# A change to a kernel

A Trainium2 kernel in raw Bass. Each change is traced through the code before it is run; then its result is given, and at the end why.

## The inputs

From the reference program:

~~~python
kernel_name = 'mk_macaron_d2_jaxref_r8_44bf91'
~~~

The reference program's inputs, by name, type and shape:

~~~text
L0_attn_x: float32 [8, 512, 128]
L0_attn_qkv_w: float32 [384, 128]
L0_attn_proj_w: float32 [128, 128]
L0_attn_alpha_log: float32 [16]
L0_attn_beta_log: float32 [16]
L0_ffn_router_w: float32 [8, 128]
L0_ffn_w1_all: float32 [8, 128, 128]
L0_ffn_w2_all: float32 [8, 128, 128]
L1_attn_in_proj_weight: float32 [384, 128]
L1_attn_in_proj_bias: float32 [384]
L1_attn_out_proj_weight: float32 [128, 128]
L1_attn_out_proj_bias: float32 [128]
L1_ffn_w_gate: float32 [352, 128]
L1_ffn_w_up: float32 [352, 128]
L1_ffn_w_down: float32 [128, 352]
~~~

## The kernel

This version passes the check below. Parts that the changes do not touch are left out, as marked.

~~~python
import concourse.bass as bass
import concourse.mybir as mybir
from contextlib import ExitStack
F32 = mybir.dt.float32
U32 = mybir.dt.uint32
ACT = mybir.ActivationFunctionType
ALU = mybir.AluOpType
AX = mybir.AxisListType.X
P = 128
B, T, C = 8, 512, 128
TPB = T // P
NT = B * TPB
GROUPS = B
# ... lines 14 to 25 left out
def ds(start, size):
    return bass.ds(start, size)
class Chain:
# ... lines 29 to 32 left out
    def add(self, ins):
        ins.then_inc(self.sem, 1)
        self.k += 1
        return self.k
    def need(self, k):
        self.eng.wait_ge(self.sem, self.base + k)
    def settle(self):
        self.need(self.k)
    def link(self, ins):
        self.add(ins)
        self.settle()
def macaron(nc, x, qkv_w, proj_w, alpha_log, beta_log, router_w, w1, w2,
            in_w, in_b, out_w, out_b, w_gate, w_up, w_down, out):
    with ExitStack() as ctx:
        def sb(name, shape, dt=F32):
            return ctx.enter_context(nc.sbuf_tensor(name, shape, dt))
        def sem(name):
            return ctx.enter_context(nc.semaphore(name))
        x_sb = sb("x_sb", [P, NT, C])
        ident = sb("ident", [P, P])
        causal = sb("causal", [P, CH])
        headsel = sb("headsel", [P, HQ])
        blockdiag = sb("blockdiag", [P, P])
# ... lines 56 to 62 stand in the diff
        rraw = sb("rraw", [E, C])
        fraw = sb("fraw", [P, 6 * P + FK])
        wT = sb("wT", [P, 8, P])
        rT = sb("rT", [P, E])
        w1_sb = sb("w1_sb", [P, E, P])
        w2_sb = sb("w2_sb", [P, E, C])
        gateT = sb("gateT", [P, FK])
# ... lines 70 to 76 stand in the diff
        meanvar = sb("meanvar", [P, 8, 2])
        vareps = sb("vareps", [P, 8])
        rstd = sb("rstd", [P, 8])
        negmean = sb("negmean", [P, 8])
        shift = sb("shift", [P, 8])
        xn = sb("xn", [P, 8, C])
        xnT = sb("xnT", [P, 8 * P])
        relu_h = sb("relu_h", [P, 2, T])
        sq_h = sb("sq_h", [P, 2, T])
        logits = sb("logits", [P, TPB, E])
        diff = sb("diff", [P, TPB, E, E])
        rank = sb("rank", [P, TPB, E])
        top = sb("top", [P, TPB])
        ex = sb("ex", [P, TPB, E])
        exs = sb("exs", [P, TPB, E])
        den = sb("den", [P, TPB])
        gates = sb("gates", [P, TPB, E])
        shared = sb("shared", [P, 12288])
        def part(start, n, pattern, **dims):
            return shared[:, start:start + n].rearrange(pattern, **dims)
        phi_q = sb("phi_q", [P, T])
        phi_k = sb("phi_k", [P, T])
        q_bd = part(0, 4096, "p (s h t) -> p s h t", s=2, h=HQ)
        k_tok = sb("k_tok", [P, TPB, C])
        v_tok = sb("v_tok", [P, 2, TPB, C])
# ... lines 102 to 105 left out
        qT = part(0, 1024, "p (b t) -> p b t", b=B)
        kT = part(1024, 1024, "p (b t) -> p b t", b=B)
        v_att = part(2048, 1024, "p (b f) -> p b f", b=B)
        sc = part(3072, 1024, "p (b a h) -> p b a h", b=B, a=B)
        prod = part(4096, 8192, "p (s a f) -> p s a f", s=B, a=B)
        turned = sb("turned", [P, B, P])
        red = sb("red", [P, B, H])
        rec = sb("rec", [P, B, H])
        ffn_work = sb("ffn_work", [P, 5 * TPB * FI + 2 * TPB * C + 128])
# ... lines 115 to 119 left out
        fq_x = fq_bufs("fq_x", 5 * TPB * FI, TPB * C)
# ... lines 121 to 125 left out
        def bank(k, *dims):
            n = 1
            for d in dims:
                n *= d
            v = ps[:, k, 0:n]
            if len(dims) == 2:
                v = v.rearrange("p (a b) -> p a b", a=dims[0])
            if len(dims) == 3:
                v = v.rearrange("p (a b c) -> p a b c", a=dims[0], b=dims[1])
            return v
        s_ident, s_const = sem("s_ident"), sem("s_const")
        s_x0, s_x, s_w, s_fw, s_w12 = sem("s_x0"), sem("s_x"), sem("s_w"), sem("s_fw"), sem("s_w12")
        s_head, s_par = sem("s_head"), sem("s_par")
        s_prep_pe, s_prep_act, s_prep_dve = sem("s_prep_pe"), sem("s_prep_act"), sem("s_prep_dve")
        s_fv, s_fm, s_fq = sem("s_fv"), sem("s_fm"), sem("s_fq")
        s_prep_pool, s_fraw0 = sem("s_prep_pool"), sem("s_fraw0")
        s_out = sem("s_out")
        s_passed_dve, s_passed_pe, s_passed_pool = sem("s_passed_dve"), sem("s_passed_pe"), sem("s_passed_pool")
        PHASES = ["moe_a", "linatt", "moe_b", "ffn_a", "att", "ffn_b"]
        NAMES = ["dve_chain", "pool_chain", "var_ready", "rstd_ready", "xn_ready",
                 "tr_done", "xnT_ready", "x_done"]
        MORE = {
            "moe": ["logits_done", "sub_ready", "exp_ready", "up_done", "relu_done", "sq_ready", "down_done",
                    "out_free"],
            "linatt": ["qk_done", "phi_ready", "qbd_ready", "qall_zero", "qall_ready", "kv_done", "ktok_ready",
                       "vtok_ready",
                       "state_done", "state_masked", "prefix_ready", "score_done", "probs_ready",
# ... lines 153 to 159 stand in the diff
        }
        S = {ph: {n: sem(f"{ph}_{n}") for n in NAMES + MORE[ph.split("_")[0]]} for ph in PHASES}
        wqkvT, projT, inT, woT = wT[:, 0:3, :], wT[:, 3, :], wT[:, 4:7, :], wT[:, 7, :]
        def tile_b(i, j):
# ... lines 164 to 169 stand in the diff
            return type(i) is not int or i < n
        def linatt_bodies(eng, body):
            body(0, 0)
            with eng.Fori(0, (GROUPS - 4) // 2) as pair:
                body(2 * pair + 1, 1)
                body(2 * pair + 2, 0)
            for i in range(GROUPS - 3, GROUPS):
                body(i, i % 2)
        block = ctx.enter_context(nc.Block())
        @block.sync
        def _(sp_q):
            sp_q.dma_start(x_sb[:, 0:TPB, :], x[0, :, :].rearrange("(c p) f -> p c f", p=P)).then_inc(s_x0, 16)
            sp_q.dma_start(rraw[:, :], router_w).then_inc(s_w, 16)
            sp_q.dma_start(wraw[:, 0:3, :], qkv_w.rearrange("(k p) f -> p k f", p=P)).then_inc(s_w, 16)
            sp_q.dma_start(wraw[:, 3, :], proj_w).then_inc(s_w, 16)
            sp_q.dma_start(wraw[:, 4:7, :], in_w.rearrange("(k p) f -> p k f", p=P)).then_inc(s_w, 16)
            sp_q.dma_start(wraw[:, 7, :], out_w).then_inc(s_w, 16)
            for b in range(1, B):
                sp_q.dma_start(x_sb[:, TPB * b:TPB * b + TPB, :],
                               x[b, :, :].rearrange("(c p) f -> p c f", p=P)).then_inc(s_x, 16)
# ... lines 190 to 197 left out
            with sp_q.Fori(0, GROUPS) as i:
                sp_q.wait_ge(last["x_done"], i + 1)
                sp_q.dma_start(out[ds(i, 1), :, :].rearrange("a (c p) f -> p (a c) f", p=P),
# ... lines 201 to 203 left out
        def _(pool):
            prep = Chain(pool, s_prep_pool)
            one = prep.link
            one(nc.gpsimd.memset(ident[:, :], 0.0))
            one(nc.gpsimd.memset(minus_half[:, :], -0.5))
            one(nc.gpsimd.affine_select(out=ident[:, :], in_=ident[:, :], compare_op=ALU.not_equal, fill=1.0,
                                        base=0, pattern=[[-1, P]], channel_multiplier=1))
            pool.sem_inc(s_ident, 1)
            nc.gpsimd.memset(fraw[:, :], 0.0).then_inc(s_fraw0, 1)
            def ln_group(s, i, n):
                pool.wait_ge(s["var_ready"], i + 1)
                pool.sem_inc(s_passed_pool, 1)
                nc.gpsimd.tensor_scalar(vareps[:, 0:n], meanvar[:, 0:n, 1], LN_EPS, None,
                                        ALU.add).then_inc(s["pool_chain"], 1)
                nc.gpsimd.tensor_scalar(negmean[:, 0:n], meanvar[:, 0:n, 0], -1.0, None,
                                        ALU.mult).then_inc(s["pool_chain"], 1)
                pool.wait_ge(s["pool_chain"], 3 * i + 2)
                nc.gpsimd.tensor_tensor(rstd[:, 0:n], vareps[:, 0:n], minus_half[:, 0:n],
                                        ALU.pow).then_inc(s["pool_chain"], 1)
                pool.wait_ge(s["pool_chain"], 3 * i + 3)
                nc.gpsimd.tensor_tensor(shift[:, 0:n], negmean[:, 0:n], rstd[:, 0:n],
                                        ALU.mult).then_inc(s["rstd_ready"], 1)
            ln_group(S["moe_a"], 0, TPB)
            one(nc.gpsimd.memset(blockdiag[:, :], 1.0))
            one(nc.gpsimd.memset(causal[:, :], 1.0))
# ... lines 229 to 235 stand in the diff
            one(nc.gpsimd.affine_select(out=tiebreak[:, :, :], in_=tiebreak[:, :, :], compare_op=ALU.is_ge, fill=0.5,
                                    base=0, pattern=[[-1, E], [1, E]], channel_multiplier=0))
            for c in range(NCH):
                v = causal[CH * c:CH * c + CH, :]
                one(nc.gpsimd.affine_select(out=v, in_=v, compare_op=ALU.is_ge, fill=0.0, base=0,
                                        pattern=[[1, CH]], channel_multiplier=-1))
                v = headsel[CH * c:CH * c + CH, :]
                one(nc.gpsimd.affine_select(out=v, in_=v, compare_op=ALU.is_ge, fill=0.0, base=0,
                                        pattern=[[-HD, HQ]], channel_multiplier=1))
            bd = blockdiag[:, :].rearrange("p (h d) -> p h d", d=HD)
            one(nc.gpsimd.affine_select(out=bd, in_=bd, compare_op=ALU.is_ge, fill=0.0, base=0,
                                    pattern=[[-HD, H], [0, HD]], channel_multiplier=1))
            one(nc.gpsimd.affine_select(out=bd, in_=bd, compare_op=ALU.is_ge, fill=0.0, base=HD - 1,
                                    pattern=[[HD, H], [0, HD]], channel_multiplier=-1))
            for c in range(NCH):
                v = headsel[CH * c:CH * c + CH, :]
                one(nc.gpsimd.affine_select(out=v, in_=v, compare_op=ALU.is_ge, fill=0.0, base=HD - 1,
                                        pattern=[[HD, HQ]], channel_multiplier=-1))
            pool.sem_inc(s_const, 1)
            def linatt_prefix(s, i, side):
                st = state[:, side, :, :, :].rearrange("p j c f -> p (j c) f")
                pool.wait_ge(s["state_masked"], 4 * i + 4)
                for k in range(1, TPB * NCH - 1):
                    nc.gpsimd.tensor_tensor(st[:, k, :], st[:, k, :], st[:, k - 1, :],
                                            ALU.add).then_inc(s["prefix_ready"], 1)
                    pool.wait_ge(s["prefix_ready"], i * (TPB * NCH - 2) + k)
            for ph in PHASES:
                s = S[ph]
                if ph == "linatt":
                    nc.gpsimd.memset(q_all, 0.0).then_inc(s["qall_zero"], 1)
                    ln_group(s, 0, TPB)
                    ln_group(s, 1, TPB)
                    linatt_prefix(s, 0, 0)
                    with pool.Fori(0, GROUPS // 2 - 1) as pair:
                        i = 2 * pair
                        ln_group(s, i + 2, TPB)
                        linatt_prefix(s, i + 1, 1)
                        ln_group(s, i + 3, TPB)
# ... lines 274 to 281 stand in the diff
        @block.scalar
        def _(act):
            act.dma_start(head_par[:, 0:1], alpha_log.rearrange("(h a) -> h a", a=1).to_broadcast([H, HD])
                          .rearrange("h (d a) -> h d a", a=1)).then_inc(s_head, 16)
            act.dma_start(head_par[:, 1:2], beta_log.rearrange("(h a) -> h a", a=1).to_broadcast([H, HD])
                          .rearrange("h (d a) -> h d a", a=1)).then_inc(s_head, 16)
            act.dma_start(w1_sb[:, :, :], w1.rearrange("e c f -> c e f")).then_inc(s_w12, 16)
            act.dma_start(w2_sb[:, :, :], w2.rearrange("e f c -> f e c")).then_inc(s_w12, 16)
# ... lines 290 to 296 stand in the diff
            nc.scalar.activation(sp[:, 1, :], sp[:, 0, :], ACT.Exp, scale=-1.0).then_inc(s_prep_act, 1)
            act.wait_ge(s_prep_act, 2)
            nc.scalar.activation(sp[:, 2, :], sp[:, 1, :], ACT.Ln, bias=1.0).then_inc(s_prep_act, 1)
            def magnitude(v, m):
                return nc.scalar.activation(m, v, ACT.Abs, scale=2.0 ** 22)
            act.wait_ge(s_prep_pe, 1)
            nc.scalar.activation(rT[:, :], bank(0, E), ACT.Copy).then_inc(s_prep_act, 1)
            act.wait_ge(s_prep_pe, 2)
            nc.scalar.activation(wT[:, 0:4, :], bank(1, 4, P), ACT.Copy).then_inc(s_prep_act, 1)
            act.wait_ge(s_prep_pe, 3)
            nc.scalar.activation(wT[:, 4:7, :].rearrange("p a (h d) -> p a h d", d=HD),
                                 bank(2, 3 * P).rearrange("p (h a d) -> p a h d", a=3, d=HD), ACT.Copy)
            nc.scalar.activation(wT[:, 7, :], bank(2, 4, P)[:, 3, :], ACT.Copy).then_inc(s_prep_act, 1)
            def fp4_weights_out():
                act.wait_ge(s_prep_pe, 4)
                nc.scalar.activation(gateT[:, :], bank(3, FK), ACT.Copy).then_inc(s_prep_act, 1)
                act.wait_ge(s_prep_pe, 5)
                nc.scalar.activation(upT[:, :], bank(4, FK), ACT.Copy).then_inc(s_prep_act, 1)
                act.wait_ge(s_prep_pe, 6)
                nc.scalar.activation(downT[:, :, :], bank(5, 3, P), ACT.Copy).then_inc(s_prep_act, 1)
                act.wait_ge(s_const, 1)
                nc.scalar.activation(headcols[:, H:2 * H], blockdiag[:, :].rearrange("p (h d) -> p h d", d=HD)[:, :, 0],
                                     ACT.Copy).then_inc(s_prep_act, 1)
            def normalise(s, i, n, tile, begin=0, into=0):
# ... lines 321 to 324 left out
                if n != TPB // 2:
                    a.then_inc(s["xn_ready"], 1)
# ... lines 327 to 329 left out
            def moe(s, nxt, first):
# ... lines 331 to 333 left out
                def body(i, more, side):
                    for e in range(E):
# ... lines 336 to 352 left out
                        if e == 6 and not more and first:
                            evac_xnT(nxt, 0)
                if first:
                    normalise(s, 0, TPB, tile_b)
                    evac_xnT(s, 0)
                with act.Fori(0, GROUPS // 2 - 1) as pair:
# ... lines 359 to 363 left out
            def linatt(s, nxt):
                def front(i, side):
                    act.wait_ge(s["kv_done"], 2 * i + 2)
                    nc.scalar.activation(v_tok[:, side, :, :], bank(0, TPB, C), ACT.Copy).then_inc(s["vtok_ready"], 1)
# ... lines 368 to 397 left out
            def att(s):
# ... lines 399 to 419 left out
                def scores_half(i, k):
                    act.wait_ge(s["score_done"], 2 * i + k + 1)
                    nc.scalar.activation(turned[:, 4 * k:4 * k + 4, :], bank(6 + k, 4, P),
                                         ACT.Copy).then_inc(s["scT_ready"], 1)
                def ctx_half(i, k):
                    act.wait_ge(s["ctx_done"], B * i + 4 * k + 4 + B)
                    nc.scalar.activation(turned[:, 4 * k:4 * k + 4, :], bank(6 + k, 4, P), ACT.Identity,
                                         bias=in_b_col[:, 2:3]).then_inc(s["ctxT_ready"], 1)
                def ahead(i):
                    act.wait_ge(s["tr_done"], 2 * i)
                    normalise(s, i, B, tile_t)
# ... lines 431 to 445 left out
                act.wait_ge(s_par, 64)
                normalise(s, 0, B, tile_t)
# ... lines 448 to 452 left out
                with act.Fori(0, TPB - 2) as i:
# ... lines 454 to 456 left out
            def ffn(s, first):
# ... lines 458 to 490 left out
                if not first:
# ... lines 492 to 499 left out
                with act.Fori(0, GROUPS - 2) as i:
# ... lines 501 to 503 left out
            moe(S["moe_a"], S["linatt"], True)
            linatt(S["linatt"], S["moe_b"])
            moe(S["moe_b"], S["ffn_a"], False)
            fp4_weights_out()
            ffn(S["ffn_a"], True)
            att(S["att"])
            ffn(S["ffn_b"], False)
        @block.vector
        def _(dve):
# ... lines 513 to 515 left out
            class Fp4:
# ... lines 517 to 523 left out
                def wide(self, a):
                    return a.unsqueeze(2).to_broadcast([P, self.nblk, BLK])
                def largest(self):
                    self.t = self.ch.add(nc.vector.tensor_reduce(self.mx, self.src3, AX, ALU.max,
                                                                 apply_absolute_value=True))
                def scales(self):
                    self.ch.need(self.t)
                    self.ch.add(nc.vector.tensor_scalar(self.sl, self.mx, -1.0 / 6.0, -1e-12, ALU.mult, ALU.min))
                    self.t = self.ch.add(nc.vector.tensor_scalar(self.rs, self.mx, (1.0 + 2.0 ** -22) / 6.0, 1e-12,
                                                                 ALU.mult, ALU.max))
                def inverse(self):
                    self.ch.need(self.t)
                    self.t = self.ch.add(nc.vector.reciprocal(self.rs, self.rs))
# ... lines 537 to 540 left out
                def snap(self):
                    dve.wait_ge(self.sized, self.nth)
                    self.t = self.ch.add(nc.vector.scalar_tensor_tensor(self.v, self.m, MAGIC, self.v, ALU.max, ALU.add))
                def unbias(self):
                    self.ch.need(self.t)
                    self.t = self.ch.add(nc.vector.scalar_tensor_tensor(self.v, self.m, MAGIC, self.v, ALU.max,
# ... lines 547 to 551 left out
            prep.add(nc.vector.tensor_scalar(sp[:, 3, :], head_par[:, :], 0.0, None, ALU.max))
            w4 = Fp4(prep, fq_h, fraw[:, :], blocks(fraw[:, :]), blocks(fraw[:, :]), s_fv, s_fm, 1, s_fq)
            def denominator_base():
                dve.wait_ge(s_prep_act, 3)
                prep.link(nc.vector.tensor_tensor(sp[:, 4, :], sp[:, 3, :], sp[:, 2, :], ALU.add))
                prep.link(nc.vector.tensor_scalar(sp[:, 5, :], sp[:, 4, :], 1e-6, None, ALU.add))
# ... lines 558 to 560 left out
            def denominator_part(k):
                tokens = slice(P * k, P * k + P)
                prep.link(nc.vector.reciprocal(pos[:, tokens], pos[:, tokens]))
                for hh in range(HQ):
                    prep.add(nc.vector.tensor_scalar(rden[:, hh, tokens], pos[:, tokens], headsel[:, hh:hh + 1], None,
                                                     ALU.mult))
            def ln_sums(ch, i, tiles, tile):
                for j in tiles:
                    ch.add(nc.vector.bn_stats(stats[:, j, :], tile(i, j)))
            def ln_moments(s, ch, n):
                ch.settle()
                dve.sem_inc(s_passed_dve, 1)
                for j in range(n):
                    ch.add(nc.vector.bn_aggr(meanvar[:, j, :], stats[:, j, :]))
                ch.settle()
                dve.sem_inc(s["var_ready"], 1)
# ... lines 577 to 579 left out
            def moe(s, nxt, first):
                ch = Chain(dve, s["dve_chain"])
                def gating(i, between):
                    tb = tiebreak[:, :, :].rearrange("p a b -> p (a b)").unsqueeze(1).to_broadcast([P, TPB, E * E])
                    df = diff[:, :, :, :].rearrange("p j a b -> p j (a b)")
                    dve.wait_ge(s["logits_done"], i + 1)
                    copied = ch.add(nc.vector.tensor_copy(logits[:, :, :], bank(1, TPB, E)))
                    between(0)
                    ch.need(copied)
                    ch.add(nc.vector.tensor_reduce(top[:, :], logits[:, :, :], AX, ALU.max))
                    for j in range(TPB):
                        l = logits[:, j, :]
                        compared = ch.add(nc.vector.tensor_tensor(diff[:, j, :, :], l.unsqueeze(1).to_broadcast([P, E, E]),
                                                                  l.unsqueeze(2).to_broadcast([P, E, E]), ALU.subtract))
                    between(1)
                    ch.need(compared)
                    nc.vector.tensor_tensor(ex[:, :, :], logits[:, :, :],
                                            top[:, :].unsqueeze(2).to_broadcast([P, TPB, E]),
                                            ALU.subtract).then_inc(s["sub_ready"], 1)
                    lifted = ch.add(nc.vector.scalar_tensor_tensor(df, df, TIE, tb, ALU.mult, ALU.add))
                    between(2)
                    ch.need(lifted)
                    ahead = ch.add(nc.vector.tensor_scalar(df, df, 0.0, None, ALU.is_gt))
                    between(3)
                    ch.need(ahead)
                    ch.link(nc.vector.tensor_reduce(rank[:, :, :], diff[:, :, :, :], AX, ALU.add))
                def gating_end(i):
# ... lines 607 to 609 left out
                    ch.link(nc.vector.tensor_reduce(den[:, :], ex[:, :, :], AX, ALU.add))
                    ch.link(nc.vector.reciprocal(den[:, :], den[:, :]))
                    ch.link(nc.vector.scalar_tensor_tensor(gates[:, :, :], ex[:, :, :], 0.5,
                                                           den[:, :].unsqueeze(2).to_broadcast([P, TPB, E]),
                                                           ALU.mult, ALU.mult))
                def body(i, more, ahead):
                    gating_end(i)
                    def accumulate(e, j):
                        if j == 0:
                            dve.wait_ge(s["down_done"], i * E + e + 3)
                            dve.wait_ge(s["out_free"], i * E + e + 4)
                        t = nc.vector.scalar_tensor_tensor(tile_b(i, j), bank(4 + e % 4, TPB, C)[:, j, :],
                                                           gates[:, j, e:e + 1], tile_b(i, j), ALU.mult, ALU.add)
                        if j == TPB - 1:
                            t.then_inc(s["out_free"], 1)
                    for e in range(E):
# ... lines 626 to 630 left out
                        if e == 5 and more:
                            dve.wait_ge(s["xn_ready"], i + 2)
# ... lines 633 to 636 left out
                        if e == 5 and not more:
                            dve.wait_ge(nxt["xn_ready"], 1)
                            ln_stats(nxt, ch, 1, TPB, tile_b)
                        if not first and more and not ahead:
# ... lines 641 to 646 left out
                dve.sem_inc(s["out_free"], 4)
                if first:
                    dve.wait_ge(s_x0, 16)
                    ln_stats(s, ch, 0, TPB, tile_b)
                    dve.wait_ge(s_x, 16 * (B - 1))
                    dve.wait_ge(s["xn_ready"], 1)
# ... lines 653 to 656 left out
                with dve.Fori(0, GROUPS - 2) as i:
                    ch.start(i * PER["moe"] + pre)
                    body(i, True, True)
                    assert ch.k == PER["moe"], ("moe", ch.k)
                ch.start((GROUPS - 2) * PER["moe"] + pre)
                body(GROUPS - 2, True, False)
                body(GROUPS - 1, False, False)
                dve.wait_ge(s["out_free"], GROUPS * E + 4)
            def linatt(s, nxt):
                ch = Chain(dve, s["dve_chain"])
                bd = blockdiag[:, :].unsqueeze(1).to_broadcast([P, TPB, P])
                def features(i):
                    dve.wait_ge(s["qk_done"], 2 * i + 1)
                    nc.vector.tensor_scalar(phi_k[:, :], bank(2, T), 0.0, ATT_EPS, ALU.max, ALU.add).then_inc(s["phi_ready"], 1)
                    dve.wait_ge(s["kv_done"], 2 * i + 1)
                    nc.vector.tensor_scalar(k_tok[:, :, :], bank(3, TPB, C), 0.0, ATT_EPS, ALU.max,
                                            ALU.add).then_inc(s["ktok_ready"], 1)
                    dve.wait_ge(s["qk_done"], 2 * i + 2)
                    nc.vector.tensor_scalar(phi_q[:, :], bank(1, T), 0.0, ATT_EPS, ALU.max, ALU.add).then_inc(s["phi_ready"], 1)
# ... lines 676 to 686 left out
                def scores(i, j, side):
                    dve.wait_ge(s["score_done"], TPB * i + j + 1)
                    nc.vector.tensor_tensor(probs[:, side, j, :, :], bank(4 + j % 2, H, CH),
                                            causal[:, :].unsqueeze(1).to_broadcast([P, H, CH]),
                                            ALU.mult).then_inc(s["probs_ready"], 1)
                def pick(i, c):
# ... lines 693 to 697 left out
                    nc.vector.tensor_reduce(attT[:, :, :].rearrange("p j (c n) -> p j c n", c=NCH)[:, :, c, :],
                                            picked[:, c % 2, :, :, :].rearrange("p j h n -> p j n h"),
                                            AX, ALU.add).then_inc(s["attT_ready"], 1)
                def residual(i):
                    dve.wait_ge(s["proj_done"], i + 1)
                    nc.vector.tensor_tensor(group_b(i), bank(2, TPB, C), group_b(i), ALU.add).then_inc(s["x_done"], 1)
                def body(i, side):
                    if known_below(i, GROUPS - 1):
                        ch.start(i * PER["linatt"] + pre)
                    if known_below(i, GROUPS - 2):
                        dve.wait_ge(s["xn_ready"], i + 2)
                        ln_stats(s, ch, i + 2, TPB, tile_b)
                        assert ch.k == PER["linatt"], ("linatt", ch.k)
                    elif i == GROUPS - 2:
                        dve.wait_ge(s["xn_ready"], GROUPS)
# ... lines 713 to 748 left out
                prep.settle()
                pre = ch.k
                linatt_bodies(dve, body)
                dve.wait_ge(nxt["xn_ready"], 1)
# ... lines 753 to 755 left out
            def att(s, nxt):
                ch = Chain(dve, s["dve_chain"])
                def qk(i, b):
                    if b in (0, 4):
                        dve.wait_ge(s["lin_ready"], 6 * i + 3 + b // 4)
                    dve.wait_ge(s["ctx_done"], B * i + b + 1)
                    nc.vector.tensor_tensor(prod[:, b, :, :], kT[:, :, :],
                                            qT[:, b, :].unsqueeze(1).to_broadcast([P, B, P]),
                                            ALU.mult).then_inc(s["qk_ready"], 1)
                def less_max(i, k):
                    dve.wait_ge(s["sc_turned"], 2 * i + k + 1)
                    scores = bank(4 + k, 4, B, H)
                    ch.link(nc.vector.tensor_reduce(red[:, 4 * k:4 * k + 4, :], scores.rearrange("p b a h -> p b h a"),
                                                    AX, ALU.max))
                    nc.vector.tensor_tensor(sc[:, 4 * k:4 * k + 4, :, :], scores,
                                            red[:, 4 * k:4 * k + 4, :].unsqueeze(2).to_broadcast([P, 4, B, H]),
                                            ALU.subtract).then_inc(s["sub_ready"], 1)
                def normal(i, k):
                    dve.wait_ge(s["exp_ready"], 2 * i + k + 1)
                    half, r = sc[:, 4 * k:4 * k + 4, :, :], rec[:, 4 * k:4 * k + 4, :]
                    ch.link(nc.vector.tensor_reduce(r, half.rearrange("p b a h -> p b h a"), AX, ALU.add))
                    ch.link(nc.vector.reciprocal(r, r))
                    ch.link(nc.vector.tensor_tensor(half, half, r.unsqueeze(2).to_broadcast([P, 4, B, H]), ALU.mult))
                def pv(i, b):
                    if b == 0:
                        dve.wait_ge(s["lin_ready"], 6 * i + 6)
                    dve.wait_ge(s["score_done"], 2 * i + b // 4 + 1)
                    nc.vector.tensor_tensor(prod[:, b, :, :].rearrange("p a (h d) -> p a h d", h=H),
                                            v_att[:, :, :].rearrange("p a (h d) -> p a h d", h=H),
                                            sc[:, b, :, :].unsqueeze(3).to_broadcast([P, B, H, HD]),
# ... lines 786 to 796 stand in the diff
                        dve.wait_ge(s["xn_ready"], i + 2)
                        ln_stats(s, ch, i + 2, B, tile_t)
                    normal(i, 0)
                    for b in range(4):
                        pv(i, b)
                    less_max(i, 1)
                    normal(i, 1)
                    for b in range(4, B):
                        pv(i, b)
                    if more:
                        for b in range(B):
                            qk(i + 1, b)
                    residual(i, 0)
                    if not more:
                        ln_stats(nxt, ch, 0, TPB, tile_b)
                    residual(i, 1)
                dve.sem_inc(s["out_free"], 2)
                ln_sums(ch, 0, [B - 1], tile_t)
                ln_moments(s, ch, B)
                ln_sums(ch, 1, range(B), tile_t)
                dve.wait_ge(s["xn_ready"], 1)
                ln_moments(s, ch, B)
                for b in range(B):
                    qk(0, b)
                pre = ch.k
                with dve.Fori(0, TPB - 2) as i:
                    ch.start(i * PER["att"] + pre)
                    body(i, True, True)
                    assert ch.k == PER["att"], ("att", ch.k)
                ch.start((TPB - 2) * PER["att"] + pre)
                body(TPB - 2, True, False)
                body(TPB - 1, False, False)
            def ffn(s, first):
                ch = Chain(dve, s["dve_chain"])
                hflat = hid[:, :, :].rearrange("p j f -> p (j f)")
                def residual(i):
                    dve.wait_ge(s["down_done"], i * TPB + TPB)
                    nc.vector.scalar_tensor_tensor(group_b(i), bank(7, TPB, C), 0.5, group_b(i),
                                                   ALU.mult, ALU.add).then_inc(s["x_done"], 1)
                def x_stream(i):
                    start = TPB if type(i) is int and i == 1 else 0
                    xflat = xn[:, start:start + TPB, :].rearrange("p j f -> p (j f)")
                    return Fp4(ch, fq_x, xflat, blocks(xflat), blocks(xflat), s["x_divided"], s["x_sized"], i + 1,
                               s["xq_ready"])
                def x_alone(i):
                    dve.wait_ge(s["xn_ready"], i + 1)
                    x4 = x_stream(i)
                    x4.largest()
                    x4.scales()
                    x4.inverse()
                    x4.divide()
                    x4.snap()
                    x4.unbias()
                    x4.rescale()
                def body(i, ahead, behind):
                    if ahead:
# ... lines 853 to 866 left out
                    if ahead:
                        dve.wait_ge(s["xn_ready"], i + 3)
# ... lines 869 to 881 left out
                if not first:
                    dve.wait_ge(s["xn_ready"], 1)
# ... lines 884 to 890 left out
                with dve.Fori(1, GROUPS - 2) as i:
                    ch.start((i - 1) * PER["ffn"] + pre)
                    body(i, True, True)
                    assert ch.k == PER["ffn"], ("ffn", ch.k)
                pre += (GROUPS - 3) * PER["ffn"]
# ... lines 896 to 898 left out
                if first:
                    dve.wait_ge(s["x_done"], GROUPS - 1)
                    ln_sums(ch, 0, range(B - 1), tile_t)
                residual(GROUPS - 1)
                dve.wait_ge(s["x_done"], GROUPS)
            moe(S["moe_a"], S["linatt"], True)
            linatt(S["linatt"], S["moe_b"])
            moe(S["moe_b"], S["ffn_a"], False)
            ffn(S["ffn_a"], True)
            att(S["att"], S["ffn_b"])
            ffn(S["ffn_b"], False)
        @block.tensor
        def _(pe):
# ... lines 912 to 920 left out
            def fp4_weights_turned():
                pe.wait_ge(s_fq, 1)
                pe.wait_ge(S["moe_b"]["out_free"], 4 + E * (GROUPS - 1) + 6)
# ... lines 924 to 929 left out
            def mm(o, a, b, start=True, stop=True, **kw):
                return nc.tensor.matmul(o, a, b, start=start, stop=stop, **kw)
            def tok(j):
                return xnT[:, P * j:P * j + P]
            def transposes(s, i):
                pe.wait_ge(s["xn_ready"], i + 1)
# ... lines 936 to 938 left out
            def moe(s, nxt, first):
                def router(i, side):
                    pe.wait_ge(s["xnT_ready"], i + 1)
                    for j in range(TPB):
                        t = mm(bank(1, TPB, E)[:, j, :], tok(TPB * side + j), rT[:, :])
                    t.then_inc(s["logits_done"], 1)
                def up(i, e, side):
                    if e >= 2:
                        pe.wait_ge(s["relu_done"], i * E + e - 1)
                    mm(bank(2 + e % 2, T), w1_sb[:, e, :], xnT[:, T * side:T * side + T]).then_inc(s["up_done"], 1)
                def down(i, e):
                    pe.wait_ge(s["sq_ready"], i * E + e + 1)
                    pe.wait_ge(s["out_free"], i * E + e + 1)
                    for j in range(TPB):
                        t = mm(bank(4 + e % 4, TPB, C)[:, j, :], sq_h[:, e % 2, P * j:P * j + P], w2_sb[:, e, :])
                    t.then_inc(s["down_done"], 1)
                def body(i, more, side):
                    for e in range(E):
# ... lines 957 to 966 left out
                        if e == 5 and not more and first:
                            transposes(nxt, 0)
                pe.sem_inc(s["down_done"], 2)
                if first:
                    transposes(s, 0)
                else:
                    pe.wait_ge(S["linatt"]["x_done"], GROUPS)
                router(0, 0)
                up(0, 0, 0)
                with pe.Fori(0, GROUPS // 2 - 1) as pair:
# ... lines 977 to 981 left out
            def linatt(s, nxt):
                def project_in(i):
                    pe.wait_ge(s["xnT_ready"], i + 1)
                    mm(bank(2, T), wqkvT[:, 1, :], xnT[:, 0:T]).then_inc(s["qk_done"], 1)
                    for a, k in ((1, 3), (2, 0)):
                        for j in range(TPB):
                            t = mm(bank(k, TPB, C)[:, j, :], tok(j), wqkvT[:, a, :])
                        t.then_inc(s["kv_done"], 1)
                    mm(bank(1, T), wqkvT[:, 0, :], xnT[:, 0:T]).then_inc(s["qk_done"], 1)
                def states(i, half, side):
# ... lines 992 to 998 left out
                    for j in range(TPB):
                        for c in (2 * half, 2 * half + 1):
                            r = slice(CH * c, CH * c + CH)
                            t = mm(bank(4 + c % 2, TPB, P)[:, j, :], k_tok[r, j, :], v_tok[r, side, j, :],
                                   tile_position=(CH * c, 0))
                    t.then_inc(s["state_done"], 1)
                def scores(i):
                    pe.wait_ge(s["phi_ready"], 2 * i + 2)
                    pe.wait_ge(s["qall_ready"], HQ * i + HQ)
                    for j in range(TPB):
# ... lines 1009 to 1012 left out
                        pe.sem_inc(s_passed_pe, 1)
                        for c in range(NCH):
                            cols = slice(P * j + CH * c, P * j + CH * c + CH)
                            t = mm(bank(4 + j % 2, H, CH)[CH * c:CH * c + CH, :, :], phi_k[:, cols],
                                   q_all[:, :, cols], tile_position=(0, CH * c))
                        t.then_inc(s["score_done"], 1)
                def attend(i, half, side):
                    if half == 0:
                        pe.wait_ge(s["probs_ready"], HQ * i + HQ)
                        pe.wait_ge(s["prefix_ready"], (TPB * NCH - 2) * i + TPB * NCH - 2)
                        pe.sem_inc(s_passed_pe, 1)
                    for c in (2 * half, 2 * half + 1):
                        if half == 1:
                            pe.wait_ge(s["att_used"], NCH * i + c - 1)
                        first = 1 if c == 0 else 0
                        for j in range(first, TPB):
                            pj, pc = divmod(NCH * j + c - 1, NCH)
                            mm(bank(6 + c % 2, TPB, P)[:, j, :], state[:, side, pj, pc, :],
                               q_bd[:, side, :, P * j + CH * c:P * j + CH * c + CH],
                               start=j == first, stop=True, skip_group_check=True)
                    for j in range(TPB):
                        for c in (2 * half, 2 * half + 1):
                            r = slice(CH * c, CH * c + CH)
                            for g in range(HQ):
                                t = mm(bank(6 + c % 2, TPB, P)[CH * g:CH * g + CH, j, :],
# ... lines 1038 to 1041 left out
                def project_out(i):
# ... lines 1043 to 1045 left out
                    for j in range(TPB):
                        t = mm(bank(2, TPB, C)[:, j, :], attT[:, j, :], projT)
                    t.then_inc(s["proj_done"], 1)
# ... lines 1049 to 1073 left out
            def att(s):
                def transposes_b(i):
                    pe.wait_ge(s["xn_ready"], i + 1)
                    if type(i) is not int:
                        pe.wait_ge(s["out_free"], 2 * i)
# ... lines 1079 to 1085 left out
                def make_qk(i):
                    for n in range(4):
# ... lines 1088 to 1090 left out
                        mm(bank(2 + n % 2, T), inT[:, 1 - n // 2, :],
                           xnT[:, T * (n % 2):T * (n % 2) + T]).then_inc(s["lin_done"], 1)
                def make_v(i):
                    for n in range(4, 6):
                        slot(i, n)
                        for j in range(4):
                            t = mm(bank(2 + n % 2, 4, C)[:, j, :], tok(4 * (n % 2) + j), inT[:, 2, :])
                        t.then_inc(s["lin_done"], 1)
                def score(i, k):
                    pe.wait_ge(s["qk_ready"], B * i + 4 * k + 4)
                    for odd in range(2):
                        sel = headcols[:, H - H * odd:3 * H - H * odd]
                        for pair in range(4):
                            r = slice(CH * pair, CH * pair + CH)
                            t = mm(bank(6 + k, 4, P)[r, :, :], sel, prod[:, 4 * k:4 * k + 4, 2 * pair + odd, :],
                                   start=odd == 0, stop=odd == 1, tile_position=(0, CH * pair))
                    t.then_inc(s["score_done"], 1)
                def turn(i, k):
                    pe.wait_ge(s["scT_ready"], 2 * i + k + 1)
                    for j in range(4):
                        t = nc.tensor.transpose(bank(4 + k, 4, P)[:, j, :], turned[:, 4 * k + j, :], ident[:, :])
                    t.then_inc(s["sc_turned"], 1)
                def context(i, b):
                    pe.wait_ge(s["pv_ready"], B * i + b + 1)
                    for a in range(B):
                        t = mm(bank(6 + b // 4, 4, P)[:, b % 4, :], prod[:, b, a, :], ident[:, :],
                               start=a == 0, stop=a == B - 1)
                    t.then_inc(s["ctx_done"], 1)
# ... lines 1119 to 1127 stand in the diff
                    turn(i, 0)
                    score(i, 1)
                    if more:
                        transposes_b(i + 1)
                    turn(i, 1)
                    if more:
                        make_qk(i + 1)
                    for b in range(B):
                        context(i, b)
                    if more:
                        make_v(i + 1)
                    project_out(i, 0)
                    project_out(i, 1)
                pe.wait_ge(s_par, 64)
                pe.sem_inc(s["ctx_done"], B)
                transposes_b(0)
                make_qk(0)
                make_v(0)
                with pe.Fori(0, TPB - 1) as i:
                    body(i, True)
                body(TPB - 1, False)
            def ffn(s, first):
                def gate_up(i):
                    pe.wait_ge(s["xnT_ready"], i + 1)
                    for j in range(TPB):
                        if j >= 2:
                            pe.wait_ge(s["silu_ready"], i * TPB + j - 1)
                        mm(bank(1 + j % 2, FI), tok(j), gateT[:, 0:FI]).then_inc(s["gate_done"], 1)
                        if j >= 2:
                            pe.wait_ge(s["up_ready"], i * TPB + j - 1)
                        mm(bank(3 + j % 2, FI), tok(j), upT[:, 0:FI]).then_inc(s["up_done"], 1)
# ... lines 1159 to 1162 left out
                def down(i, j):
                    pe.wait_ge(s["hT_ready"], i * TPB + j + 1)
                    for k in range(3):
                        t = mm(bank(7, TPB, C)[:, j, :], hqT[:, j % 2, k, :], downT[:, k, :], start=k == 0, stop=k == 2)
# ... lines 1167 to 1176 left out
                    if ahead:
                        x_transposes(i + 2)
                    pe.wait_ge(s["hq_ready"], i + 1)
                    hidden_transposes(i, 0)
                    hidden_transposes(i, 1)
                    for j in range(TPB):
                        down(i, j)
                        if j + 2 < TPB:
                            hidden_transposes(i, j + 2)
                x_transposes(0)
                gate_up(0)
                x_transposes(1)
                with pe.Fori(0, GROUPS - 2) as i:
                    body(i, True, False)
                body(GROUPS - 2, False, False)
                body(GROUPS - 1, False, True)
            moe(S["moe_a"], S["linatt"], True)
            linatt(S["linatt"], S["moe_b"])
            moe(S["moe_b"], S["ffn_a"], False)
            fp4_weights_turned()
# ... lines 1197 to 1203 stand in the diff
def kernel(**inputs):
    import numpy as _np
    import concourse.bacc as _bacc
    from concourse import mybir as _mybir
    from concourse.bass_utils import run_bass_kernel_spmd as _run
    nc = _bacc.Bacc("TRN2", target_bir_lowering=False, num_devices=1)
    arrays, args = {}, []
    for name in _INS:
        a = _np.ascontiguousarray(inputs[name])
        arrays[f"in_{name}_dram"] = a
        args.append(nc.dram_tensor(f"in_{name}_dram", a.shape, _mybir.dt.from_np(a.dtype), kind="ExternalInput").ap())
    out = nc.dram_tensor("out_0_dram", (B, T, C), F32, kind="ExternalOutput").ap()
    macaron(nc, *args, out)
    r = _run(nc, [arrays], core_ids=[0])
    return r.results[0]["out_0_dram"]
~~~

## The check

Each version is built for the chip and then run in the instruction-level simulator with its race detector on. The run must end, and the outputs must be finite and agree with the reference within bounds. A version can fail by a data race, a semaphore race, a deadlock, NaN or inf, wrong values, a read of memory that it has not written, or a refusal by the build. The simulator fills memory that was never written with NaN and refuses most reads of bytes that still belong to an earlier tile.

## Change 1, to the kernel above

~~~diff
--- before.py
+++ after.py
@@ -56,7 +56,6 @@
         headcols = sb("headcols", [P, 3 * H])
         tiebreak = sb("tiebreak", [P, E, E])
         minus_half = sb("minus_half", [P, 8])
-        ones_row = sb("ones_row", [1, P])
         pos = sb("pos", [P, T])
         rden = sb("rden", [P, HQ, T])
         wraw = sb("wraw", [P, 8, P])
@@ -70,7 +69,7 @@
         upT = sb("upT", [P, FK])
         downT = sb("downT", [P, 3, P])
         in_b_col = sb("in_b_col", [P, 3])
-        out_b_row = sb("out_b_row", [1, C])
+        out_b_all = sb("out_b_all", [P, C])
         head_par = sb("head_par", [P, 2])
         sp = sb("sp", [P, 8, 2])
         stats = sb("stats", [P, 8, 6])
@@ -153,7 +152,7 @@
                        "att_done", "att_used", "attT_ready", "proj_done"],
             "att": ["lin_done", "lin_ready", "qk_ready", "score_done", "scT_ready", "sc_turned", "sub_ready",
                     "exp_ready", "pv_ready",
-                    "ctx_done", "ctxT_ready", "proj_done", "out_free"],
+                    "ctx_done", "ctxT_ready", "proj_done", "out_free", "bias_added"],
             "ffn": ["gate_done", "up_done", "silu_ready", "up_ready", "hid_done", "xq_ready",
                     "h_divided", "h_sized", "x_divided", "x_sized", "hq_ready",
                     "htr_done", "hT_ready", "down_done"],
@@ -164,6 +163,9 @@
             return x_sb[:, ds(i * TPB + j, 1), :].rearrange("p a f -> p (a f)")
         def group_b(i):
             return x_sb[:, ds(i * TPB, TPB), :]
+        x_by_slot = x_sb[:, :, :].rearrange("p (b i) f -> p i b f", i=TPB)
+        def slots_t(i, first, n):
+            return x_by_slot[:, ds(i, 1), first:first + n, :].rearrange("p a b f -> p (a b) f")
         def tile_t(i, b):
             return x_sb[:, ds(i + TPB * b, 1), :].rearrange("p a f -> p (a f)")
         def known_below(i, n):
@@ -229,7 +231,6 @@
             one(nc.gpsimd.memset(headsel[:, :], 1.0))
             one(nc.gpsimd.memset(tiebreak[:, :, :], -0.5))
             one(nc.gpsimd.memset(headcols[:, :], 0.0))
-            one(nc.gpsimd.memset(ones_row[:, :], 1.0))
             one(nc.gpsimd.memset(hq[:, :, FI:FK], 0.0))
             one(nc.gpsimd.iota(pos[:, :], pattern=[[1, T]], base=1, channel_multiplier=0,
                            allow_small_or_imprecise_dtypes=True))
@@ -274,8 +275,19 @@
                         linatt_prefix(s, i + 2, 0)
                     linatt_prefix(s, GROUPS - 1, 1)
                 elif ph == "att":
-                    with pool.Fori(0, TPB) as i:
-                        ln_group(s, i, B)
+                    def add_bias(i):
+                        pool.wait_ge(s["xn_ready"], i + 1)
+                        nc.gpsimd.tensor_tensor(slots_t(i, 0, B), slots_t(i, 0, B),
+                                                out_b_all[:, :].unsqueeze(1).to_broadcast([P, B, C]),
+                                                ALU.add).then_inc(s["bias_added"], 1)
+                    pool.wait_ge(s_par, 64)
+                    ln_group(s, 0, B)
+                    ln_group(s, 1, B)
+                    with pool.Fori(0, TPB - 2) as i:
+                        add_bias(i)
+                        ln_group(s, i + 2, B)
+                    add_bias(TPB - 2)
+                    add_bias(TPB - 1)
                 else:
                     with pool.Fori(1 if ph == "moe_a" else 0, GROUPS) as i:
                         ln_group(s, i, TPB)
@@ -290,7 +302,7 @@
             for a in range(3):
                 act.dma_start(in_b_col[:, a:a + 1], in_b.rearrange("(h a d o) -> h a d o", a=3, d=HD, o=1)[:, a, :, :]
                               ).then_inc(s_par, 16)
-            act.dma_start(out_b_row[:, :], out_b.rearrange("(a f) -> a f", a=1)).then_inc(s_par, 16)
+            act.dma_start(out_b_all[:, :], out_b.rearrange("(a f) -> a f", a=1).to_broadcast([P, C])).then_inc(s_par, 16)
             act.wait_ge(s_head, 32)
             nc.scalar.activation(sp[:, 0, :], head_par[:, :], ACT.Abs).then_inc(s_prep_act, 1)
             act.wait_ge(s_prep_act, 1)
@@ -786,11 +798,9 @@
                                             ALU.mult).then_inc(s["pv_ready"], 1)
                 def residual(i, k):
                     dve.wait_ge(s["proj_done"], 2 * i + k + 1)
-                    for j in range(4):
-                        ch.add(nc.vector.tensor_tensor(tile_t(i, 4 * k + j), bank(k, 4, C)[:, j, :],
-                                                       tile_t(i, 4 * k + j), ALU.add))
-                    ch.settle()
-                    dve.sem_inc(s["out_free"], 1)
+                    dve.wait_ge(s["bias_added"], i + 1)
+                    nc.vector.tensor_tensor(slots_t(i, 4 * k, 4), bank(k, 4, C), slots_t(i, 4 * k, 4),
+                                            ALU.add).then_inc(s["out_free"], 1)
                 def body(i, more, ahead2):
                     less_max(i, 0)
                     if ahead2:
@@ -1119,9 +1129,7 @@
                 def project_out(i, k):
                     pe.wait_ge(s["ctxT_ready"], 2 * i + k + 1)
                     for j in range(4):
-                        o = bank(k, 4, C)[:, j, :]
-                        mm(o, ones_row[:, :], out_b_row[:, :], stop=False)
-                        t = mm(o, turned[:, 4 * k + j, :], woT, start=False)
+                        t = mm(bank(k, 4, C)[:, j, :], turned[:, 4 * k + j, :], woT)
                     t.then_inc(s["proj_done"], 1)
                 def body(i, more):
                     score(i, 0)
@@ -1197,7 +1205,7 @@
             ffn(S["ffn_a"], True)
             att(S["att"])
             ffn(S["ffn_b"], False)
-PER = {"moe": 21, "linatt": 8, "att": 32, "ffn": 20}
+PER = {"moe": 21, "linatt": 8, "att": 24, "ffn": 20}
 _INS = ['L0_attn_x', 'L0_attn_qkv_w', 'L0_attn_proj_w', 'L0_attn_alpha_log', 'L0_attn_beta_log',
         'L0_ffn_router_w', 'L0_ffn_w1_all', 'L0_ffn_w2_all', 'L1_attn_in_proj_weight', 'L1_attn_in_proj_bias',
         'L1_attn_out_proj_weight', 'L1_attn_out_proj_bias', 'L1_ffn_w_gate', 'L1_ffn_w_up', 'L1_ffn_w_down']
~~~

### Trace

1. The hunks in order.
   - `ones_row` [1, P] is removed from SBUF.
   - `out_b_row` [1, C] becomes `out_b_all` [P, C].
   - The att semaphore list gains `bias_added`.
   - `x_by_slot` and `slots_t(i, first, n)` are new views of `x_sb`.
   - The Pool memset of `ones_row` goes.
   - Pool's att branch now has `add_bias`, an early `s_par` wait, two `ln_group` calls, a two-trip loop and two closing `add_bias` calls.
   - The ACT-queue DMA of `out_b` becomes a broadcast to P partitions, still +16 on `s_par`.
   - DVE att `residual(i, k)` drops four chained adds, the settle and `sem_inc(out_free)`. It becomes a wait on `bias_added` and one instruction that increments `out_free`, over bank k (0 or 1).
   - PE `project_out` drops the bias matmul.
   - `PER["att"]` goes from 32 to 24.

2. Space and names. A tile with fewer partitions still reserves its bytes on all 128, so `out_b_row` and `out_b_all` both cost 512 B per partition, and 512 B are freed by `ones_row`. The printed uses of both old names are all replaced. The semaphores per phase add up to 48 + 16 + 17 + 14 + 28 = 123, plus about twenty singles, under the 256 on the core, of which some are reserved.

3. The DMA. `s_par` receives three `in_b_col` DMAs and this one, 4 × 16 = 64, so `pool.wait_ge(s_par, 64)` needs all four in full. The source repeats with step 0 and the destination names each element once. `out_b_all` is complete before Pool's first `add_bias`.

4. The view. `"p (b i) f -> p i b f"` with i=TPB=4 gives slot = 4b + i, b = 0..7. `tile_t(i, b)` is also slot i + 4b. So `slots_t(3, 0, 4)` is slots 3, 7, 11, 15, and `slots_t(3, 4, 4)` is 19, 23, 27, 31. The regroup `(a b)` joins a size-1 dim of step 128 with b of step 512; with a of size 1 the result is step 512, count n. Whether the builder's rearrange accepts that is not printed, but the pattern is expressible. Both Pool operands are in SBUF. The DVE instruction has one PSUM input and one SBUF input, which is legal, and its shapes are [P, 4, C] on each side.

5. Pool order and deadlock. `ln_group` runs for 0 and 1, then trip i=0 runs `add_bias(0)`, `ln_group(2)`, and trip i=1 runs `add_bias(1)`, `ln_group(3)`. Then come `add_bias(2)` and `add_bias(3)`. Groups 0..3 each appear once. Could `add_bias(0)` block something it needs? It waits for `xn_ready` 1, from ACT `normalise(s, 0, B, tile_t)`, which needs `rstd_ready` 1 from `ln_group(0)`, already issued. `ln_group(1)` needs `var_ready` 2, which DVE gives after `wait_ge(s["xn_ready"], 1)`. `ln_group(2)` needs `var_ready` 3 from DVE body 0, where `ln_stats(s, ch, i + 2, ...)` stands before either residual. DVE residual 0 waits for `bias_added` 1, available by then. For the last group, `add_bias(3)` needs `xn_ready` 4, which follows `ln_group(3)`. No cycle appears.

6. Does Pool overwrite x while someone reads it? Group i is read by DVE bn_stats, then by ACT normalise. `xn_ready` i+1 comes from ACT's last normalise instruction, which depends on `rstd_ready`, which depends on `var_ready` after `ch.settle()`. ACT is strict FIFO, per the Trainium skill on the Tensor engine. DVE reads of group i+2 touch other slots. DVE's write of group i waits for `bias_added` i+1. This place closes.

7. PE. Each `mm(bank(k, 4, C)[:, j, :], turned..., woT)` is now a one-instruction group with start and stop both true on disjoint columns, so cleared bits harm nothing. Reuse of banks 0 and 1 hangs on `out_free`. It starts at 2 and gains 2 per i as before, now attached to the reading instruction itself, so an increment means that read and write are complete. The visible wait `pe.wait_ge(s["out_free"], 2 * i)` keeps its meaning.

8. The chain count. The old residual added 4 per call, two calls per trip, 8 in all: 32 − 8 = 24. As a check, `ln_stats` over 8 tiles is 8 + 8 = 16, two `less_max` give 2, two `normal` give 6: 16 + 2 + 6 = 24. The assert holds, and the waits based on `ch.start` agree.

9. The removed block took `ch.settle()` with it. What on DVE follows a residual closely? In a looped trip, `residual(i, 0)` is followed by `residual(i, 1)`, on disjoint slots. In the last trip, `body(TPB - 1, False, False)`, i = 3, the order is `residual(i, 0)`, then `if not more: ln_stats(nxt, ch, 0, TPB, tile_b)`, then `residual(i, 1)`. `tile_b(0, j)` is slot j, so 0, 1, 2, 3. `residual(3, 0)` writes slots 3, 7, 11, 15. Slot 3 is in both sets.

10. Is there a wait between that write and the bn_stats of slot 3? The residual's only increment is `.then_inc(s["out_free"], 1)`, taking it from 8 to 9, and DVE waits on `out_free` nowhere in the printed att code. The residual is not in the chain, so a chain wait placed ahead of the reads would only cover older instructions. `ln_sums` is `ch.add(nc.vector.bn_stats(stats[:, j, :], tile(i, j)))` for each j, with no wait before it. The first settle is in `ln_moments`, after the four reads. The three-line definition of `ln_stats` itself is left out; its call form, and the split use of `ln_sums` and `ln_moments` elsewhere, indicate that it calls these two. The earlier code had the residual's own settle in front of the reads.

11. Does same-queue order close it? The Trainium skill's Vector engine page says that the DRAIN does not make a same-engine read-after-write safe, and that a semaphore is wanted. It also measured that one intervening DVE op removes the stale read, and here bn_stats of slots 0, 1, 2 stand between. That makes a wrong value less likely, but it orders nothing for a detector that works from semaphores. The kernel itself guards this hazard: `dve.wait_ge(s["x_done"], GROUPS - 1)` stands before `ln_sums(ch, 0, range(B - 1), tile_t)` in `ffn`, and `accumulate` waits for `out_free` before it rereads its own tile.

12. Slots 0, 1, 2 were written in earlier trips. Later chained DVE instructions were settled since, for example the `ch.link` calls in `normal`, so these reads are ordered. `residual(3, 1)` writes 19, 23, 27, 31; the next phase's group 1 uses slots 4..7, of which slot 7 is covered by the settle in `ln_moments`. The later groups' waits are left out, and nothing printed shows a second fault.

13. Weighing. Deadlock, counts, space, the bias arithmetic and the Pool accesses all close. What remains is the DVE write of slot 3 in `residual(3, 0)` and the DVE bn_stats read of slot 3 with no semaphore between them, present on every schedule. A builder objection to the `(a b)` regroup is only possible. The forecast is that the race detector reports a read-after-write on `x_sb` at the end of the att phase.

Verdict before the run: it fails with a data race (chance of passing: 12 in 100).

### Result

The version failed with a data race.

~~~text
RaceCondition: Single-core race (core 0)
READ(x_sb) without proper synchronization with prior op WRITE(x_sb) which is DVE instruction #1521, but this READ is only synchronized with DVE instructions through #1520.
Prior Instruction I-3964 : DVE TensorTensor wait:S[att_bias_added]>=4 out=[dt.float32@x_sb_set+384:[[4096, 128], [512, 4], [1, 128]]] in=[dt.float32@ps_set:[[4096, 128], [1, 512]], dt.float32@x_sb_set+384:[[4096, 128], [512, 4], [1, 128]]] op=AluOpType.add  update:S[att_out_free]++1
Current Instruction I-3968 : DVE BNStats out=[dt.float32@stats_set+18:[[48, 128], [1, 6]]] in=[dt.float32@x_sb_set+384:[[4096, 128], [1, 128]]]  update:S[att_dve_chain]++1
~~~

## Trying a fix

Steps 9 to 11 found it: write #1521 is `residual(3, 0)`, read I-3968 is bn_stats of slot 3 (offset 384). DVE must wait on its increment before `ln_stats(nxt, ...)`; `out_free` is then 2 + 2·3 + 1 = 9, or `2 * i + 3`.

~~~diff
--- before.py
+++ after.py
@@ -819,4 +819,5 @@
                     residual(i, 0)
                     if not more:
+                        dve.wait_ge(s["out_free"], 2 * i + 3)
                         ln_stats(nxt, ch, 0, TPB, tile_b)
                     residual(i, 1)
~~~

The count 9 is reached only when `residual(3, 0)` completes, so slots 3 and 7 are settled, and no chain count changes. The increment of `residual(3, 1)` comes after the wait on the same queue, so it cannot race. Slots 19 to 31 are covered by the settle of the next phase's first `ln_moments`. Reuse of bank 1 by `gate_up(0)` rests on left-out waits, likely `xq_ready`, and remains the main risk; a pass is expected. Chance of passing: 88 in 100.

The patched version passed the check.

The run confirms that `2 * i + 3` ends the race; it was not run on a chip. The wait cures the fault. It stands before the statistics of all four slots, though only the read of slot 3 needs it. The forecast's "next phase's first `ln_moments`" is false for slots 19 to 31: that one precedes `residual(3, 1)`. A later wait on the DVE chain, in left-out lines, very likely covers them. The remark on `xq_ready` guesses at left-out lines.

## Why change 1 failed

The deciding rule is that engine order does not make a same-engine read after write safe. It stands in the Trainium skill's page on the Vector engine, and the race detector applies it too.

Before the change, the four adds were in the chain and `ch.settle()` at the end of `residual` held back the reads. That page's measurement on trn2, one intervening DVE op removing the stale read, makes it likely that only the checker objects; the failing version was not run on a chip.

The trace in hindsight. The forecast was right, and steps 9 and 10 decided it; both hold. Recounts agree: 16 + 2 + 6 = 24 chain increments and 123 phase semaphores. Step 10 took the body of `ln_stats` from its call form; the chained `BNStats` in the message bears that out. Steps 5 and 6 rest partly on left-out ACT lines for `xn_ready`. The doubt in step 4 about the `(a b)` regroup is settled: the pattern built, with step 512 and count 4. The patched version passed with one wait added and no other line changed.

To carry over. When several chained instructions and their settle are merged into one instruction that signals another semaphore, list the later reads of its output on the same engine and find before each a wait on that new semaphore, or on the increment of a later compute instruction of that engine, or an explicit drain, above all in the last trip, where the next phase's reads begin under a different slot numbering.
